# A change to a kernel

A Trainium2 kernel in raw Bass. Each change is traced through the code before it is run; then its result is given, and at the end why.

## The inputs

The reference program's inputs, by name, type and shape:

~~~text
x: float32 [1, 256, 512]
ctx_2048: float32 [1, 4096, 512]
L0_xattn_wq: float32 [512, 2048]
L0_xattn_wk: float32 [512, 512]
L0_xattn_wv: float32 [512, 512]
L0_xattn_wo: float32 [2048, 512]
L0_xattn_wk_ctx: float32 [512, 512]
L0_xattn_wv_ctx: float32 [512, 512]
L0_xattn_q_norm_w: float32 [128]
L0_xattn_k_norm_w: float32 [128]
L0_attn_W_in: float32 [2320, 512]
L0_attn_conv_w: float32 [1280, 4]
L0_attn_conv_b: float32 [1280]
L0_attn_dt_bias: float32 [16]
L0_attn_A_log: float32 [16]
L0_attn_D: float32 [16]
L0_attn_norm_weight: float32 [1024]
L0_attn_W_out: float32 [512, 1024]
L0_ffn_gate_w: float32 [512, 32]
L0_ffn_wg: float32 [32, 512, 192]
L0_ffn_wu: float32 [32, 512, 192]
L0_ffn_wd: float32 [32, 192, 512]
L0_ffn_sg: float32 [512, 384]
L0_ffn_su: float32 [512, 384]
L0_ffn_sd: float32 [384, 512]
~~~

## The kernel

This version passes the check below. Parts that the changes do not touch are left out, as marked.

~~~python
import numpy as np
import concourse.bass as bass
from concourse import mybir
F32 = mybir.dt.float32
F32R = mybir.dt.float32r
ALU = mybir.AluOpType
ACT = mybir.ActivationFunctionType
AX = mybir.AxisListType.X
P = 128
L, DM = 256, 512
TT = L // P
KD = DM // P
# ... lines 13 to 16 left out
REP = NH // NKV
TK = TC + L
KTILES = TK // P
NPAIR = KTILES // 2
CH = 512
NCHK = TC // CH + 1
# ... lines 23 to 27 left out
PIECE = 1024
# ... lines 29 to 34 left out
NEXP = 4
EXP_STEP = 1024
# ... lines 37 to 40 left out
DI, NS, MH, MP = 1024, 128, 16, 64
DX = DI + 2 * NS
DCONV = 4
PAD = DCONV - 1
NCT = DX // P
PAIRS = (8, 0, 2, 4, 6)
NE, FE, TOPK, FS = 32, 192, 6, 384
# ... lines 48 to 59 left out
    def take(self, name, shape, dtype=F32, parts=P):
        n = 4 * int(np.prod(shape))
        n = (n + 31) // 32 * 32
        assert self.used + n <= self.size, (name, self.used, n, self.size)
        t = self.nc.alloc_sbuf_tensor_at(name, [parts, *shape], dtype, offset=self.base + self.used)
        self.used += n
        return t
# ... lines 67 to 72 left out
    def wait_ge(self, sem, value):
        if self.seen.get(sem.name, 0) < value:
            self.seen[sem.name] = value
            self.e.wait_ge(sem, value)
class Plan:
# ... lines 78 to 122 left out
    def add(self, h, qt, c, bank=None):
        bank = self.next_bank() if bank is None else bank
# ... lines 125 to 151 left out
def build_program(nc, t):
    from contextlib import ExitStack
    ctx = ExitStack()
    with ctx:
        def sem(name):
            return ctx.enter_context(nc.semaphore(name))
# ... lines 158 to 165 left out
        bank = [ctx.enter_context(nc.psum_tensor(f"bank{i}", [P, 512], F32)) for i in range(8)]
# ... lines 167 to 169 left out
        keep = region["keep"]
        x_sb = keep.take("x_sb", [TT, DM])
        ident = keep.take("ident", [P])
# ... lines 173 to 176 left out
        stats = keep.take("stats", [TT, 6])
        moments = keep.take("moments", [TT, 2])
# ... lines 179 to 187 left out
        gate_w = keep.take("gate_w", [KD, NE])
# ... lines 189 to 235 left out
        w_xb = sp_.take("w_xb", [KD, 2 * NS + MH])
# ... lines 237 to 240 left out
        w_z = w_in.take("w_z", [KD, DI])
        w_xa = w_in.take("w_xa", [KD, DI])
        x_pad = m23.take("x_pad", [NCT, PAD + L])
        xc = m23.take("xc", [NCT, L])
        gate = m23.take("gate", [TT, DI])
        mv = region["s01"].again()
        w_out = mv.take("w_out", [DI // P, DM])
        decays = [mv.take(f"decays{i}", [MH, P]) for i in range(2)]
        mp = region["pt"].again()
        xdt = [mp.take(f"xdt{i}", [MH, MP]) for i in range(2)]
        state = mp.take("state", [DI])
        y = Region(nc, region["q"].base + 24576, 8192).take("y", [TT, DI])
        xD = Region(nc, region["v"].base + 24576, 8192).take("xD", [TT, DI])
        xds = Region(nc, region["k"].base + 5 * 6144, 4096).take("xds", [DI])
        ms = Region(nc, region["v"].base + 32768, 2048)
# ... lines 256 to 261 stand in the diff
        b_nat = keep.take("b_nat", [NS])
        junk = Region(nc, m23.base, 4096).take("junk", [DI])
        yT = Region(nc, m23.base + 4096, 8192).take("yT", [DI // P, L])
        ysum = keep.take("ysum", [TT, 1])
        yrs = keep.take("yrs", [TT, 1])
# ... lines 267 to 270 left out
        e_hl = [reg.take(f"e_hl{i}", [2, 3, 512], F32R) for i, reg in enumerate([hq, hq, hs, hs, fs])]
        over_xc = Region(nc, m23.base + 14464, 10240)
        fn = over_xc.take("fn", [TT, DM])
        fT = over_xc.take("fT", [KD, L])
        over_gate = Region(nc, m23.base + 24704, 8192)
        fT_parts = over_gate.take("fT_parts", [2, KD, L], F32R)
        fT_hl = [fT_parts[:, 0], fT_parts[:, 1]]
        comb = region["s01"].again().take("comb", [NE, L])
# ... lines 279 to 285 left out
        scores_x = fs.take("scores_x", [TT, NE + 2])
        replaced = fs.take("replaced", [TT, NE + 2])
        top = fs.take("top", [TT, 8])
        cw = fs.take("cw", [TT, NE])
        csum = fs.take("csum", [TT, 1])
        crec = fs.take("crec", [TT, 1])
        cT = fs.take("cT", [L], parts=NE)
        consts = sem("consts")
        ln_stat, ln_rstd, ln_out, ln_turned = sem("ln_stat"), sem("ln_rstd"), sem("ln_out"), sem("ln_turned")
# ... lines 295 to 297 left out
        x_in, sides_in, w_raw_in = sem("in_x"), sem("in_sides"), sem("in_w_raw")
        k_out, v_out = [sem(f"out_k{i}") for i in range(2)], [sem(f"out_v{i}") for i in range(2)]
        self_out = sem("out_self")
        k_in, v_in = [sem(f"in_k{i}_then_comb") for i in range(NPIECE)], [sem(f"in_v{i}_then_comb") for i in range(NPIECE)]
        small_in, w_xb_in = sem("in_small"), sem("in_w_xb")
        w_xa_in, w_z_in, w_out_in = sem("in_w_xa"), sem("in_w_z"), sem("in_w_out")
        e_in, c_out = ctx_in + first_in, sem("out_c")
        comb_in, comb_total = (k_in + v_in)[:NE // 4], 16 * NKV
        ctx_total = [16 * (NBATCH // NCR)] * NCR + [16] * BT
        out_sent = sem("out_x")
        wc_hi, wc_lo, ctx_hi, ctx_lo, ctx_proj = sem("wc_hi"), sem("wc_lo"), sem("ctx_hi"), sem("ctx_lo"), sem("ctx_proj")
        ksq_done, kssq_done, krs_done, kn_done = sem("ksq"), sem("kssq"), sem("krs"), sem("kn")
        v_hi, v_lo, k_turned, ks_hi, ks_lo, k_tail = sem("v_hi"), sem("v_lo"), sem("k_turned"), sem("ks_hi"), sem("ks_lo"), sem("k_tail")
        w_hi, w_lo, xnT_hi, xnT_lo, rope_done = sem("w_hi"), sem("w_lo"), sem("xnT_hi"), sem("xnT_lo"), sem("rope_done")
        own_proj, own_sq, own_ssq, own_rs, own_nm, own_rot = (sem("own_" + n) for n in ("proj", "sq", "ssq", "rs", "nm", "rot"))
        own_turned, own_hi, own_lo, vself_hi, vself_lo = (sem("own_" + n) for n in ("turned", "hi", "lo", "vhi", "vlo"))
        scored, maxed, nmax, expd, pturned = sem("scored"), sem("maxed"), sem("nmax"), sem("expd"), sem("pturned")
        p_hi, p_lo, pv, inv, spread, rden_done = sem("p_hi"), sem("p_lo"), sem("pv"), sem("inv"), sem("spread"), sem("rden_done")
        ho_sum = sem("ho_sum")
        ho, oT_hi, oT_lo = sem("ho"), sem("oT_hi"), sem("oT_lo")
        wo_hi_done, wo_lo_d, wo_lo_p, wo_done, x1 = sem("wo_hi_done"), sem("wo_lo_dve"), sem("wo_lo_pool"), sem("wo_done"), sem("x1")
        uT_done, ea_done, pads_w_out, zp, gated_z = (sem(n) for n in ("uT_done", "ea_done", "pads_w_out", "zp", "gated_z"))
# ... lines 320 to 325 stand in the diff
        gate_copied, gate_sum, up_copied, up_sum = sem("gate_copied"), sem("gate_sum"), sem("up_copied"), sem("up_sum")
        e_hi, e_lo, upped, silu, weighted, prod, act_hi, act_lo, downed, last_down, o_done = (
            sem(n) for n in ("e_hi", "e_lo", "upped", "silu", "weighted", "prod", "act_hi", "act_lo", "downed", "last_down", "o_done"))
        def own_index(n):
            return n if n < TT else n - TT
# ... lines 331 to 344 left out
                port.wait_ge(rden_done, prev[1] + 1)
        H15 = NH - 1
        BANK_X = {(0, 0): 2, (0, 1): 5, (1, 0): 7, (1, 1): 4}
        BANK_DEC = {(0, 0): (1, 3), (0, 1): (4, 6), (1, 0): (5, 1), (1, 1): (7, 0)}
        BANK_Y = {(0, 0): 3, (0, 1): 6, (1, 0): 6, (1, 1): 7}
# ... lines 350 to 355 stand in the diff
                for m, (a, w) in enumerate(PRODUCTS):
                    done = e.matmul(dst, lhs(a), rhs(w), start=first and m == 0, stop=last and m == 2)
                return done
            def turn_rows(n, tt, src):
                b = 6 + tt
                for k in range(KD):
                    done = e.transpose(bank[b][:, k * P:(k + 1) * P], src[:, tt, k * P:(k + 1) * P], ident[:, :])
                done.then_inc(ln_turned, 1)
            def project(i):
# ... lines 365 to 368 left out
                for k in range(KD):
                    for n, (a, w) in enumerate(PRODUCTS):
# ... lines 371 to 407 left out
            for i in range(NT):
# ... lines 409 to 416 left out
                n, half = step_of(i)
# ... lines 418 to 421 left out
            def score(s):
                h, qt, c, b = plan.chunks[s]
                g, lo = h // REP, c * CH
# ... lines 425 to 569 left out
            for tt in range(TT):
                b, span = 6 + tt, slice(tt * P, (tt + 1) * P)
# ... lines 572 to 575 left out
            e.transpose(bank[0][:, 0:P], xc[:, 8, 0:P], ident[:, :]).then_inc(gm_bt, 1)
            def x_rows(tt, c, bank_sem, bank_count):
                b, span = BANK_X[tt, c], slice(tt * P, (tt + 1) * P)
                pe.wait_ge(xc_done, 6 + 4 * c)
                pe.wait_ge(bank_sem, bank_count)
                for i in range(4):
                    done = e.transpose(bank[b][:, i * P:(i + 1) * P], xc[:, 4 * c + i, span], ident[:, :])
                done.then_inc(xt, 1)
            def decay_rows(tt, c, q, bank_sem, bank_count):
                b, h0 = BANK_DEC[tt, c][q], 8 * c + 4 * q
                pe.wait_ge(cs_done, 1)
                pe.wait_ge(bank_sem, bank_count)
                for i in range(4):
                    done = e.transpose(bank[b][:, i * P:(i + 1) * P], cs[:, tt, h0 + i:h0 + i + 1].to_broadcast([P, P]), ident[:, :])
                done.then_inc(drow, 1)
            def y_rows(tt, c, bank_sem, bank_count):
                b = BANK_Y[tt, c]
                pe.wait_ge(dmask, NUM[tt, c] + 1)
                pe.wait_ge(xr, 2 * NUM[tt, c] + 1)
                pe.wait_ge(bank_sem, bank_count)
                for i in range(8):
                    h = 8 * c + i
# ... lines 598 to 606 stand in the diff
            x_rows(1, 0, gq, 2)
# ... lines 608 to 614 stand in the diff
            decay_rows(1, 0, 1, dsub_d, 1)
            y_rows(0, 0, dsub_a, 1)
            x_rows(1, 1, dsub_d, 2)
# ... lines 618 to 629 stand in the diff
                pe.wait_ge(bank_sem, bank_count)
# ... lines 631 to 680 stand in the diff
                                 start=k == 0, stop=False)
                        done = e.matmul(bank[b][:, 0:L], w[:, 1, m, k * P:(k + 1) * P], fT_parts[:, 0, k, :], start=False, stop=k == KD - 1)
                    done.then_inc(upped, 1)
            def down(j):
# ... lines 685 to 691 stand in the diff
                    if j == NFT - 1:
                        done.then_inc(last_down, 1)
# ... lines 694 to 707 stand in the diff
            for j in range(NFT - DOWN_LAG, NFT):
                down(j)
# ... lines 710 to 718 stand in the diff
                e.tensor_scalar(write_to[:, tt, :], x_sb[:, tt, :], moments[:, tt, 0:1], rstd[:, tt, :], ALU.subtract, ALU.mult).then_inc(ln_out, 1)
            def rest_of_k(i):
                slot, s, tb = (i // BT) % 2, i % BT, 4 + i % 2
                dve.wait_ge(ks_hi, i + 1)
                hi_at, lo_at = (k_stage[slot][:, :, j, s * P:(s + 1) * P] for j in range(2))
                e.scalar_tensor_tensor(out=lo_at, in0=bank[tb][:, :].rearrange("p (g t) -> p g t", g=NKV), scalar=k_w[:, 0:1], in1=hi_at,
                                       op0=ALU.mult, op1=ALU.subtract).then_inc(ks_lo, 1)
            def after(i):
# ... lines 727 to 730 left out
                e.tensor_scalar(k_ssq[z][:, :], k_ssq[z][:, :], 1.0 / HD, 1e-6, ALU.mult, ALU.add).then_inc(kssq_done, 1)
                dve.wait_ge(v_hi, i + 1)
                e.tensor_tensor(v_stage[slot][:, :, 1, s, :], bank[2 + z][:, :].rearrange("p (g d) -> p g d", g=NKV), v_stage[slot][:, :, 0, s, :],
                                ALU.subtract).then_inc(v_lo, 1)
                dve.wait_ge(krs_done, i + 1)
                e.tensor_tensor(heads(k_normed[z][:, :]), heads(bank[z][:, :]), per_head(k_rs[z][:, :]), ALU.mult).then_inc(kn_done, 1)
# ... lines 737 to 741 left out
            def own_split(n):
# ... lines 743 to 746 left out
                src = bank[7][:, :].rearrange("p (h t) -> p h t", h=4)
                hi, lo = (k_self[0][:, :, to], k_self[1][:, :, to]) if c == 0 else (qT[j][:, 4 * (c - 2):4 * (c - 1), to] for j in range(2))
# ... lines 749 to 775 left out
            for i in range(NT):
# ... lines 777 to 790 left out
                n, half = step_of(i)
# ... lines 792 to 797 left out
            def evict(s):
                h, qt, c, b = plan.chunks[s]
                row, lo = 2 * (h % 2) + qt, c * CH
# ... lines 801 to 817 left out
            def maximum(h, qt):
                row, m = 2 * (h % 2) + qt, 2 * h + qt
# ... lines 820 to 879 left out
            bias = dt_bias[:, :].unsqueeze(1).to_broadcast([P, TT, MH])
# ... lines 881 to 886 left out
            def softplus_steps():
# ... lines 888 to 901 left out
                yield e.scalar_tensor_tensor(out=ac_, in0=ac_, scalar=1.0, in1=s_, op0=ALU.add, op1=ALU.mult).then_inc(dtc, 1)
                yield e.tensor_scalar(rl_, v_, 0.0, None, ALU.max).then_inc(dtc, 1)
                dve.wait_ge(dtc, 16)
                yield e.scalar_tensor_tensor(out=dt_, in0=ac_, scalar=2.0, in1=rl_, op0=ALU.mult, op1=ALU.add).then_inc(dtc, 1)
                dve.wait_ge(dtc, 17)
                dve.wait_ge(ea_done, 1)
                yield e.scalar_tensor_tensor(out=dA_, in0=dt_, scalar=-1.0, in1=ea2, op0=ALU.mult, op1=ALU.mult).then_inc(dtc, 1)
            softplus = softplus_steps()
            for n, lo in enumerate(PAIRS):
                dve.wait_ge(xpad_done, n + 1)
                dve.wait_ge(pads_w_out, 1)
                for j in range(DCONV):
                    for i in range(2):
                        ct, z = lo + i, 2 * (n % 2) + i
                        if j == 0:
                            if n >= 2:
                                dve.wait_ge(xc_done, 2 * (n - 2) + i + 1)
                            e.tensor_scalar(conv_acc[z][:, :], x_pad[:, ct, 0:L], conv_w[:, ct, 0:1], None, ALU.mult).then_inc(conv, 1)
                        else:
                            dve.wait_ge(conv, 8 * n + 2 * (j - 1) + i + 1)
                            e.scalar_tensor_tensor(out=conv_acc[z][:, :], in0=x_pad[:, ct, j:j + L], scalar=conv_w[:, ct, j:j + 1], in1=conv_acc[z][:, :],
# ... lines 923 to 932 stand in the diff
            def x_rows(tt, c):
                b, hh, cc = BANK_X[tt, c], slice(8 * c, 8 * c + 8), slice(c * 512, (c + 1) * 512)
                src = bank[b][:, :].rearrange("p (h d) -> p h d", h=8)
                dve.wait_ge(xt, NUM[tt, c] + 1)
                dve.wait_ge(dtc, 17)
                e.tensor_tensor(xdt[tt][:, hh, :], src, dtb[7][:, tt, hh].unsqueeze(2).to_broadcast([P, 8, MP]), ALU.mult).then_inc(xr, 1)
                dve.wait_ge(xp, 5)
                e.tensor_tensor(xD[:, tt, cc].rearrange("p (h d) -> p h d", h=8), src, d_all[:, hh].unsqueeze(2).to_broadcast([P, 8, MP]),
                                ALU.mult).then_inc(xr, 1)
            def decay_rows(tt, c):
# ... lines 943 to 951 stand in the diff
                dve.wait_ge(gq, tt + 1)
                e.tensor_tensor(decays[tt][:, hh, :], decays[tt][:, hh, :], g_m[tt][:, :].unsqueeze(1).to_broadcast([P, 8, P]), ALU.mult).then_inc(dmask, 1)
            def y_rows(tt, c):
                b, cc, n = BANK_Y[tt, c], slice(c * 512, (c + 1) * 512), NUM[tt, c]
                dve.wait_ge(ydiag, n + 1)
                if tt:
                    dve.wait_ge(xD1, c + 1)
                else:
                    dve.wait_ge(xr, 2 * n + 2)
                e.tensor_tensor(y[:, tt, cc], bank[b][:, :], xD[:, tt, cc], ALU.add).then_inc(yrow, 1)
# ... lines 962 to 990 stand in the diff
            decay_rows(1, 0)
            mask_rows(0, 1)
            y_rows(0, 0)
# ... lines 994 to 1033 stand in the diff
                e.max(top[:, tt, :], scores_x[:, tt, :]).then_inc(topk, 1)
            for tt in range(TT):
                dve.wait_ge(topk, 1 + tt)
                e.tensor_copy(top[:, tt, TOPK:8], scores_x[:, tt, NE:NE + 2]).then_inc(topk, 1)
            for tt in range(TT):
                dve.wait_ge(topk, 3 + tt)
                e.match_replace(replaced[:, tt, :], top[:, tt, :], scores_x[:, tt, :], -4.0).then_inc(topk, 1)
            for tt in range(TT):
                dve.wait_ge(topk, 5 + tt)
                e.tensor_scalar(replaced[:, tt, 0:NE], replaced[:, tt, 0:NE], -3.0, None, ALU.is_lt).then_inc(topk, 1)
            for tt in range(TT):
                dve.wait_ge(topk, 7 + tt)
                e.tensor_tensor(cw[:, tt, :], replaced[:, tt, 0:NE], scores_x[:, tt, 0:NE], ALU.mult).then_inc(topk, 1)
            for tt in range(TT):
                dve.wait_ge(topk, 9 + tt)
                e.reduce_sum(csum[:, tt, :], cw[:, tt, :], AX).then_inc(topk, 1)
            for tt in range(TT):
                dve.wait_ge(topk, 11 + tt)
                e.tensor_scalar(csum[:, tt, :], csum[:, tt, :], 1e-20, None, ALU.add).then_inc(topk, 1)
            for tt in range(TT):
                dve.wait_ge(topk, 13 + tt)
# ... lines 1055 to 1058 left out
            def sum_gate(j):
# ... lines 1060 to 1063 left out
                e.tensor_tensor(hid[z][0][:, :], gate_2[z][:, :], bank[GATE_UP[j % 3][0]][:, 0:L], ALU.add).then_inc(gate_sum, 1)
            def sum_up(j):
# ... lines 1066 to 1069 left out
                e.tensor_tensor(up_w[z][:, :], up_2[z][:, :], bank[GATE_UP[j % 3][1]][:, 0:L], ALU.add).then_inc(up_sum, 1)
            def gate_up(j):
# ... lines 1072 to 1075 left out
                    dve.wait_ge(silu, j + 1)
                dve.wait_ge(up_sum, j + 1)
                if j >= 2:
                    dve.wait_ge(act_lo, j - 1)
                e.tensor_tensor(hid[z][1][:, :], hid[z][0][:, :], up_w[z][:, :], ALU.mult).then_inc(prod, 1)
# ... lines 1081 to 1087 stand in the diff
                    rest_of_act(j - 1)
                sum_up(j)
# ... lines 1090 to 1096 stand in the diff
            for tt in range(TT):
                dve.wait_ge(last_down, tt + 1)
                e.tensor_tensor(fn[:, tt, :], x_sb[:, tt, :], bank[4 + tt][:, :], ALU.add).then_inc(o_done, 1)
        def act_program(e):
            act = Port(e)
            def split_ctx(i):
# ... lines 1103 to 1109 left out
                e.copy(ctx_hl[z][:, 0], ctx_raw[b % NCR][:, s]).then_inc(ctx_hi, 1)
            def main_of_k(i):
# ... lines 1112 to 1117 left out
                e.activation(k_stage[slot][:, :, 0, s * P:(s + 1) * P], bank[tb][:, :].rearrange("p (g t) -> p g t", g=NKV), ACT.Copy,
                             scale=k_w[:, 0:1]).then_inc(ks_hi, 1)
# ... lines 1120 to 1162 left out
            for i in range(NT):
# ... lines 1164 to 1174 left out
                n, half = step_of(i)
# ... lines 1176 to 1186 left out
            def exponential(p):
                h, qt, i = plan.parts[p]
                row, z = 2 * (h % 2) + qt, h % 2
                lo, hi = i * EXP_STEP, (i + 1) * EXP_STEP if i < NEXP - 1 else (NCHK - 1) * CH + keys_of(qt, NCHK - 1)
# ... lines 1191 to 1205 left out
            for h in range(NH):
                z = h % 2
                for kk in range(NPAIR):
# ... lines 1209 to 1224 left out
                    if kk == SPREAD_AT:
                        act.wait_ge(spread, h + 1)
                        e.copy(rden_all[z][:, :], bank[plan.spread_bank[h]][:, 0:L]).then_inc(rden_done, 1)
# ... lines 1228 to 1233 left out
            e.activation(ea[:, :], a_log[:, :], ACT.Exp).then_inc(ea_done, 1)
            for tt in range(TT):
                act.wait_ge(ln_turned, 3 + tt)
                e.copy(uT[:, :, tt * P:(tt + 1) * P], bank[6 + tt][:, :].rearrange("p (k t) -> p k t", k=KD)).then_inc(uT_done, 1)
            act.wait_ge(dtc, 2)
            e.activation(ex_, ac_, ACT.Exp, scale=-1.0).then_inc(dt_exp, 1)
            def gate_z(tt, c):
                act.wait_ge(zp, 2 * tt + c + 1)
# ... lines 1242 to 1250 stand in the diff
            gate_z(1, 0)
# ... lines 1252 to 1265 stand in the diff
                    done = e.activation(decays[tt][:, h0 + i, :], bank[b][:, i * P:(i + 1) * P], ACT.Relu, bias=cs[:, tt, h0 + i:h0 + i + 1], scale=-1.0)
                done.then_inc(dsub_a, 1)
                rows = decays[tt][:, h0:h0 + 4, :]
                act.wait_ge(dsub_a, d + 1)
                e.activation(rows, rows, ACT.Exp, scale=-1.0).then_inc(dec_e, 1)
            def scale_of_y(tt):
                act.wait_ge(yrow, 4 * tt + 4)
                act.wait_ge(zp, 4)
                act.wait_ge(xp, 5)
                e.activation(junk[:, :], y[:, tt, :], ACT.Square, accum_out=ysum[:, tt, :]).then_inc(ysq_done, 1)
            decay_rows(0, 0)
            decay_rows(0, 1)
            for c in range(2):
                act.wait_ge(st_yo, c + 1)
                e.copy(state[:, c * 512:(c + 1) * 512], bank[(0, 2)[c]][:, :]).then_inc(bnat_st, 1)
            decay_rows(1, 0)
            decay_rows(1, 1)
            scale_of_y(0)
            scale_of_y(1)
            def main_of_e(j):
                act.wait_ge(e_in[j % NRAW], ctx_total[j % NRAW] + 16 * (j // NRAW + 1))
                if j >= NHL:
                    act.wait_ge(downed, j - NHL + 1)
                e.copy(e_hl[j % NHL][:, 0], e_raw[j % NRAW][:, :, :]).then_inc(e_hi, 1)
            def tokens_turned(tt):
# ... lines 1291 to 1304 stand in the diff
                    act.wait_ge(gate_sum, j - 1)
                e.copy(gate_2[j % 2][:, :], bank[GATE_UP[j % 3][0]][:, L:2 * L]).then_inc(gate_copied, 1)
            def copy_up(j):
                act.wait_ge(upped, 2 * j + 2)
                if j >= 2:
                    act.wait_ge(up_sum, j - 1)
                e.copy(up_2[j % 2][:, :], bank[GATE_UP[j % 3][1]][:, L:2 * L]).then_inc(up_copied, 1)
# ... lines 1312 to 1314 left out
            def main_of_act(j):
# ... lines 1316 to 1318 left out
                e.copy(act_hl[j % 3][0][:, :], hid[j % 2][1][:, :]).then_inc(act_hi, 1)
# ... lines 1320 to 1328 left out
        def pool_program(e):
# ... lines 1330 to 1358 left out
            for i in range(NT):
# ... lines 1360 to 1369 left out
                n, half = step_of(i)
# ... lines 1371 to 1374 left out
            def finish_head(h):
                pool.wait_ge(oT_hi, h + 1)
                e.tensor_tensor(outT[1][:, h, :], head_out[h % 2][:, :], outT[0][:, h, :], ALU.subtract).then_inc(oT_lo, 1)
            def rest_of_wo(i):
                if i % 2:
                    pool.wait_ge(wo_hi_done, i + 1)
                    e.tensor_tensor(wo_lo[:, i, :], wo_sb[:, i, :], wo_hi[:, i, :], ALU.subtract).then_inc(wo_lo_p, 1)
# ... lines 1382 to 1390 left out
            for tt in range(TT):
                inverse_std(2 + tt, tt)
            e.memset(x_pad[:, :, 0:PAD], 0.0).then_inc(pads_w_out, 1)
            pool.wait_ge(w_out_in, 16)
            pool.wait_ge(small_in, 112)
# ... lines 1396 to 1410 stand in the diff
                ex0, ex1 = expert_parts(j)
                half = hid[j % 2][0]
                pool.wait_ge(silu, j + 1)
                pool.wait_ge(comb_in[ex0 // 4], comb_total + 16)
                pool.wait_ge(comb_in[ex1 // 4], comb_total + 16)
                if ex0 == ex1:
                    done = e.tensor_tensor(half[:, :], half[:, :], comb[:, ex0, :], ALU.mult)
                else:
                    for p0, ex in ((0, ex0), (H2, ex1)):
                        done = e.tensor_tensor(half[p0:p0 + H2, :], half[p0:p0 + H2, :], comb[p0:p0 + H2, ex, :], ALU.mult)
                done.then_inc(weighted, 1)
        def sp_program(e):
# ... lines 1423 to 1449 left out
            def load_k(g, i, lo=None, hi=None):
                lo, hi = lo or i * PIECE, hi or min((i + 1) * PIECE, TK)
                e.dma_start(kT[:, :, lo:hi].bitcast(F32), k_spill[g][:, :, lo:hi].rearrange("l p t -> p l t")).then_inc(k_in[i], 16)
            def load_v(g, i):
                lo, hi = i * PIECE // P, min((i + 1) * PIECE, TK) // P
# ... lines 1455 to 1475 left out
            for i in range(NT):
# ... lines 1477 to 1482 left out
                n, half = step_of(i)
# ... lines 1484 to 1500 left out
            for h in range(NH):
                for kk in range(NPAIR):
# ... lines 1503 to 1511 left out
                    if n >= 0:
                        h0, k0 = divmod(n, NPAIR)
# ... lines 1514 to 1592 left out
    a["w_out"] = tiles(i["L0_attn_W_out"].T)
# ... lines 1594 to 1597 left out
    a["gate_w"] = tiles(i["L0_ffn_gate_w"])
# ... lines 1599 to 1623 left out
~~~

## The check

Each version is built for the chip and then run in the instruction-level simulator with its race detector on. The run must end, and the outputs must be finite and agree with the reference within bounds. A version can fail by a data race, a semaphore race, a deadlock, NaN or inf, wrong values, a read of memory that it has not written, or a refusal by the build. The simulator fills memory that was never written with NaN and refuses most reads of bytes that still belong to an earlier tile. The race detector takes semaphore waits and drains, with what follows from them, as order. Queue order serves between TensorE's matmuls and transposes, except in the row-tile case below; on another engine it does not order a compute instruction's write after an earlier compute instruction's read, whatever the distance. It also counts as data races, when nothing orders them, two engines on one PSUM bank and 32-partition quadrant, reads included; two matmuls from different row tiles of one tiling mode into one bank and quadrant; and two Pool instructions in which different Q7 cores both read or both write the same 16 partitions, the cores being counted from each operand's start partition. A wait on an engine's compute instruction covers its earlier compute instructions. Most reads of SBUF or PSUM bytes last written under another tensor's name are refused, padding included.

## Change 1, to the kernel above

~~~diff
--- before.py
+++ after.py
@@ -256,6 +256,7 @@
         conv_acc = [(ms if i < 2 else mv).take(f"conv_acc{i}", [L]) for i in range(4)]
         dtb = [keep.take(f"dt{i}", [TT, MH]) for i in range(9)]
         cs = keep.take("cs", [TT, MH])
+        ncs = keep.take("ncs", [TT, MH])
         ecs = keep.take("ecs", [MH])
         dec0 = keep.take("dec0", [MH])
         g_m = [keep.take(f"g_m{i}", [P]) for i in range(2)]
@@ -320,6 +321,7 @@
         dt_mm, dtc, dt_exp, xp, xpad_done, conv, xc_done = (sem(n) for n in ("dt_mm", "dtc", "dt_exp", "xp", "xpad_done", "conv", "xc_done"))
         cs_done, gm_bt, gq, bnat_st, xt, xr = (sem(n) for n in ("cs_done", "gm_bt", "gq", "bnat_st", "xt", "xr"))
         dec_exp, drow, dsub_d, dsub_a, dec_e, dmask = (sem(n) for n in ("dec_exp", "drow", "dsub_dve", "dsub_act", "dec_e", "dmask"))
+        xds_state = sem("xds_state")
         xds_off, st_yo, ydiag, yrow, xD1 = (sem(n) for n in ("xds_off", "st_yo", "ydiag", "yrow", "xD1"))
         y_turned, yT_done, ysq_done, ys2, yrs_done, yp, x2 = (sem(n) for n in ("y_turned", "yT_done", "ysq_done", "ys2", "yrs_done", "yp", "x2"))
         fT_h, fT_l, rl_ct, sg_done, sent, topk = (sem(n) for n in ("fT_h", "fT_l", "rl_ct", "sg_done", "sent", "topk"))
@@ -350,6 +352,10 @@
         GATE_UP = ((0, 1), (2, 3), (6, 7))
         NUM = {(0, 0): 0, (0, 1): 1, (1, 0): 2, (1, 1): 3}
         v_, ex_, den2_, s_, s2_, ac_, rl_, dt_, dA_ = (d[:, :, :] for d in dtb)
+        def token_halves(tt):
+            return ((0, slice(0, KD)),) if tt == 0 else ((1, slice(0, 2)), (2, slice(2, KD)))
+        def token_bank(tt, n):
+            return bank[(6, 7, 6)[n]][:, :].rearrange("p (k t) -> p k t", k=KD)
         def pe_program(e):
             pe = Port(e)
             def three(dst, lhs, rhs, first=True, last=True):
@@ -598,9 +604,9 @@
                     done = e.matmul(bank[b][:, i * MP:(i + 1) * MP], decays[tt][:, h, :], xdt[tt][:, h, :], start=True, stop=True)
                 done.then_inc(ydiag, 1)
             x_rows(0, 0, xpad_done, 3)
+            decay_rows(0, 0, 0, xpad_done, 5)
             project_z(1, 1)
-            x_rows(0, 1, cs_done, 2)
-            decay_rows(0, 0, 0, xpad_done, 5)
+            x_rows(0, 1, cs_done, 3)
             decay_rows(0, 0, 1, gated_z, 3)
             decay_rows(0, 1, 0, gated_z, 4)
             decay_rows(0, 1, 1, gq, 1)
@@ -608,7 +614,7 @@
             for c in range(2):
                 b = (0, 2)[c]
                 pe.wait_ge(bnat_st, 1)
-                pe.wait_ge(xds_off, c + 1)
+                pe.wait_ge(xds_state, c + 1)
                 pe.wait_ge(xr, 2)
                 e.matmul(bank[b][:, :], b_nat[:, :], xds[:, c * 512:(c + 1) * 512], start=True, stop=True).then_inc(st_yo, 1)
             decay_rows(1, 0, 0, xr, 4)
@@ -618,12 +624,6 @@
             y_rows(0, 1, dsub_a, 2)
             decay_rows(1, 1, 0, xr, 6)
             decay_rows(1, 1, 1, bnat_st, 2)
-            for c in range(2):
-                b = (2, 5)[c]
-                pe.wait_ge(bnat_st, 3)
-                if c:
-                    pe.wait_ge(dsub_d, 3)
-                e.matmul(bank[b][:, :], xc[:, 9, P:2 * P], state[:, c * 512:(c + 1) * 512], start=True, stop=True).then_inc(st_yo, 1)
             def turn_y(tt, c, bank_sem, bank_count):
                 b = ((1, 3), (0, 2))[tt][c]
                 pe.wait_ge(yrow, 2 * NUM[tt, c] + 2)
@@ -631,50 +631,73 @@
                 for i in range(4):
                     done = e.transpose(bank[b][:, i * P:(i + 1) * P], y[:, tt, (4 * c + i) * P:(4 * c + i + 1) * P], ident[:, :])
                 done.then_inc(y_turned, 1)
-            def project_y(tt, half):
-                b = 4 + tt
+            turn_y(0, 0, dsub_a, 3)
+            for c in range(2):
+                b = (2, 5)[c]
+                pe.wait_ge(bnat_st, 3)
+                if c:
+                    pe.wait_ge(dsub_d, 3)
+                e.matmul(bank[b][:, :], xc[:, 9, P:2 * P], state[:, c * 512:(c + 1) * 512], start=True, stop=True).then_inc(st_yo, 1)
+            def project_y(tt, half, turn_between=None):
                 pe.wait_ge(yT_done, 2 * tt + half + 1)
-                for k in range(4 * half, 4 * half + 4):
-                    done = e.matmul(bank[b][:, :], yT[:, k, tt * P:(tt + 1) * P], w_out[:, k, :], start=k == 0, stop=k == DI // P - 1)
-                if half:
-                    done.then_inc(yp, 1)
+                if tt:
+                    pe.wait_ge(yT_done, 2)
+                for b, lo, n in ((4, 0, 512),) if tt == 0 else ((5, 0, 256), (3, 256, 256)):
+                    for k in range(4 * half, 4 * half + 4):
+                        if turn_between and k == 4 * half + 2:
+                            turn_between()
+                        done = e.matmul(bank[b][:, 0:n], yT[:, k, tt * P:(tt + 1) * P], w_out[:, k, lo:lo + n], start=k == 0, stop=k == DI // P - 1)
+                    if half:
+                        done.then_inc(yp, 1)
             def route_logits(tt):
-                pe.wait_ge(fT_l, 2 * tt + 2)
+                pe.wait_ge(fT_l, 4 * tt + 2)
                 pe.wait_ge(small_in, 112)
-                pe.wait_ge(yT_done, 2)
+                pe.wait_ge(x2, 1)
                 for k in range(KD):
-                    done = e.matmul(bank[3][:, tt * NE:(tt + 1) * NE], fT[:, k, tt * P:(tt + 1) * P], gate_w[:, k, :], start=k == 0, stop=k == KD - 1)
+                    done = e.matmul(bank[4][:, tt * NE:(tt + 1) * NE], fT[:, k, tt * P:(tt + 1) * P], gate_w[:, k, :], start=k == 0, stop=k == KD - 1)
                 done.then_inc(rl_ct, 1)
-            turn_y(0, 0, dsub_a, 3)
             turn_y(0, 1, yrow, 1)
             pe.wait_ge(pads_w_out, 9)
             pe.wait_ge(xr, 8)
             project_y(0, 0)
             y_rows(1, 0, yrow, 4)
             y_rows(1, 1, dsub_d, 4)
-            project_y(0, 1)
-            turn_y(1, 0, dsub_a, 4)
-            turn_y(1, 1, xds_off, 3)
-            pe.wait_ge(xds_off, 4)
+            project_y(0, 1, turn_between=lambda: turn_y(1, 0, dsub_a, 4))
+            turn_y(1, 1, xds_off, 1)
+            pe.wait_ge(xds_off, 2)
             project_y(1, 0)
             pe.wait_ge(ln_out, 5)
             pe.wait_ge(yrow, 6)
             turn_rows(4, 0, fn)
             project_y(1, 1)
             route_logits(0)
+            def up_half(tt):
+                w, span = e_hl[0], slice(tt * P, (tt + 1) * P)
+                pe.wait_ge(e_lo, 1)
+                pe.wait_ge(yT_done, 4)
+                for k0 in (0, 2):
+                    pe.wait_ge(fT_l, 3 + k0 // 2 if tt else 1)
+                    for m, b in enumerate(GATE_UP[0]):
+                        for k in (k0, k0 + 1):
+                            e.matmul(bank[b][:, :].rearrange("p (x t) -> p x t", x=2)[:, :, span], w[:, 0, m, k * P:(k + 1) * P],
+                                     fT_parts[:, :, k, span], start=k == 0, stop=False)
+                            done = e.matmul(bank[b][:, span], w[:, 1, m, k * P:(k + 1) * P], fT_parts[:, 0, k, span], start=False, stop=k == KD - 1)
+                        if tt and k0:
+                            done.then_inc(upped, 1)
+            up_half(0)
             pe.wait_ge(ln_out, 6)
             pe.wait_ge(yrow, 8)
-            turn_rows(5, 1, fn)
+            pe.wait_ge(fT_l, 2)
+            for n, ks in token_halves(1):
+                for k in range(KD)[ks]:
+                    done = e.transpose(token_bank(1, n)[:, k], fn[:, 1, k * P:(k + 1) * P], ident[:, :])
+            done.then_inc(ln_turned, 1)
+            up_half(1)
             def up(j):
                 w = e_hl[j % NHL]
                 pe.wait_ge(e_lo, j + 1)
-                pe.wait_ge(fT_l, 3)
                 if j >= 3:
                     pe.wait_ge(prod, j - 2)
-                else:
-                    pe.wait_ge(yT_done, 4)
-                    if j == 1:
-                        pe.wait_ge(sg_done, 1)
                 for m, b in enumerate(GATE_UP[j % 3]):
                     for k in range(KD):
                         e.matmul(bank[b][:, :].rearrange("p (x t) -> p x t", x=2), w[:, 0, m, k * P:(k + 1) * P], fT_parts[:, :, k, :],
@@ -685,7 +708,7 @@
                 w = e_hl[j % NHL]
                 pe.wait_ge(act_lo, j + 1)
                 if j == 0:
-                    pe.wait_ge(x2, 2)
+                    pe.wait_ge(x2, 3)
                     pe.wait_ge(topk, 19)
                 for tt in range(TT):
                     done = three(bank[4 + tt][:, :], lambda a: act_hl[j % 3][a][:, tt * P:(tt + 1) * P], lambda d: w[:, d, 2, :], j == 0, j == NFT - 1)
@@ -694,14 +717,15 @@
                 if j < NFT - 1:
                     done.then_inc(downed, 1)
             for j in range(NFT):
-                up(j)
-                if j == 0:
+                if j:
+                    up(j)
+                else:
                     route_logits(1)
                 if j == 1:
                     pe.wait_ge(topk, 18)
-                    pe.wait_ge(x2, 2)
+                    pe.wait_ge(x2, 3)
                     for tt in range(TT):
-                        done = e.transpose(bank[4][0:NE, tt * P:(tt + 1) * P], cw[:, tt, :], ident[:, :])
+                        done = e.transpose(bank[5][0:NE, tt * P:(tt + 1) * P], cw[:, tt, :], ident[:, :])
                     done.then_inc(rl_ct, 1)
                 if j >= DOWN_LAG:
                     down(j - DOWN_LAG)
@@ -710,9 +734,10 @@
         def dve_program(e):
             dve = Port(e)
             def layernorm(n, tt, write_to):
-                e.bn_stats(stats[:, tt, :], x_sb[:, tt, :]).then_inc(ln_stat, 1)
+                if n < 5:
+                    e.bn_stats(stats[:, tt, :], x_sb[:, tt, :]).then_inc(ln_stat, 1)
                 dve.wait_ge(ln_stat, 3 * n + 1)
-                e.bn_aggr(moments[:, tt, :], stats[:, tt, :]).then_inc(ln_stat, 1)
+                e.bn_aggr(moments[:, tt, :], stats[:, tt, :] if n < 5 else stats[:, :, :]).then_inc(ln_stat, 1)
                 dve.wait_ge(ln_stat, 3 * n + 2)
                 e.tensor_scalar(shifted[:, tt, :], moments[:, tt, 1:2], 1e-5, None, ALU.add).then_inc(ln_stat, 1)
                 dve.wait_ge(ln_rstd, n + 1)
@@ -923,10 +948,12 @@
                                                    op0=ALU.mult, op1=ALU.add).then_inc(conv, 1)
                     for _ in range((1, 1, 2, 0, 0)[n]):
                         next(softplus)
-            dve.wait_ge(dt_mm, 2)
-            e.tensor_copy(cs[:, :, :].rearrange("p t h -> p (t h)"), bank[5][:, 0:TT * MH]).then_inc(cs_done, 1)
-            dve.wait_ge(cs_done, 1)
-            e.tensor_tensor(dec0[:, :], bank[5][:, 64:64 + MH], cs[:, 0, :], ALU.subtract).then_inc(cs_done, 1)
+                    if n == len(PAIRS) - 1 and j == 1:
+                        dve.wait_ge(dt_mm, 2)
+                        e.tensor_copy(cs[:, :, :].rearrange("p t h -> p (t h)"), bank[5][:, 0:TT * MH]).then_inc(cs_done, 1)
+                        e.tensor_scalar(ncs[:, :, :].rearrange("p t h -> p (t h)"), bank[5][:, 0:TT * MH], -1.0, None, ALU.mult).then_inc(cs_done, 1)
+                        dve.wait_ge(cs_done, 1)
+                        e.tensor_tensor(dec0[:, :], bank[5][:, 64:64 + MH], cs[:, 0, :], ALU.subtract).then_inc(cs_done, 1)
             for tt in range(TT):
                 dve.wait_ge(gm_bt, tt + 1)
                 e.tensor_tensor(g_m[tt][:, :], bank[6 + tt][:, 0:P], upto[:, :], ALU.mult).then_inc(gq, 1)
@@ -943,9 +970,8 @@
                 b, h0 = BANK_DEC[tt, c][0], 8 * c
                 dve.wait_ge(drow, 2 * NUM[tt, c] + 1)
                 dve.wait_ge(cs_done, 1)
-                for i in range(4):
-                    done = e.tensor_scalar(decays[tt][:, h0 + i, :], bank[b][:, i * P:(i + 1) * P], cs[:, tt, h0 + i:h0 + i + 1], 0.0, ALU.subtract, ALU.min)
-                done.then_inc(dsub_d, 1)
+                e.tensor_tensor(decays[tt][:, h0:h0 + 4, :], bank[b][:, :].rearrange("p (h l) -> p h l", h=4),
+                                cs[:, tt, h0:h0 + 4].unsqueeze(2).to_broadcast([P, 4, P]), ALU.min).then_inc(dsub_d, 1)
             def mask_rows(tt, c):
                 hh = slice(8 * c, 8 * c + 8)
                 dve.wait_ge(dec_e, 2 * NUM[tt, c] + 2)
@@ -962,29 +988,34 @@
                 dve.wait_ge(yrow, 2 * n + 1)
                 dve.wait_ge(gated_z, 2 * tt + 2)
                 e.tensor_tensor(y[:, tt, cc], y[:, tt, cc], gate[:, tt, cc], ALU.mult).then_inc(yrow, 1)
-            def turn_y(tt):
-                for c in range(2):
-                    b = ((1, 3), (0, 2))[tt][c]
-                    dve.wait_ge(y_turned, 2 * tt + c + 1)
-                    dve.wait_ge(xc_done, 10)
-                    e.tensor_copy(yT[:, 4 * c:4 * c + 4, tt * P:(tt + 1) * P], bank[b][:, :].rearrange("p (k t) -> p k t", k=4)).then_inc(yT_done, 1)
+            def turn_y(tt, c):
+                b = ((1, 3), (0, 2))[tt][c]
+                dve.wait_ge(y_turned, 2 * tt + c + 1)
+                dve.wait_ge(xc_done, 10)
+                e.tensor_copy(yT[:, 4 * c:4 * c + 4, tt * P:(tt + 1) * P], bank[b][:, :].rearrange("p (k t) -> p k t", k=4)).then_inc(yT_done, 1)
             def scale_of_y(tt):
                 dve.wait_ge(ysq_done, tt + 1)
                 e.tensor_scalar(ysum[:, tt, :], ysum[:, tt, :], 1.0 / DI, 1e-5, ALU.mult, ALU.add).then_inc(ys2, 1)
             def second_sum(tt):
-                dve.wait_ge(yp, tt + 1)
-                dve.wait_ge(yrs_done, tt + 1)
-                e.scalar_tensor_tensor(out=x_sb[:, tt, :], in0=bank[4 + tt][:, :], scalar=yrs[:, tt, :], in1=x_sb[:, tt, :],
-                                       op0=ALU.mult, op1=ALU.add).then_inc(x2, 1)
+                if tt == 0:
+                    dve.wait_ge(yp, 1)
+                    dve.wait_ge(yrs_done, 1)
+                    e.scalar_tensor_tensor(out=x_sb[:, 0, :], in0=bank[4][:, :], scalar=yrs[:, 0, :], in1=x_sb[:, 0, :],
+                                           op0=ALU.mult, op1=ALU.add).then_inc(x2, 1)
+                    return
+                dve.wait_ge(yrs_done, 2)
+                dve.wait_ge(ln_stat, 15)
+                for i in range(2):
+                    cols = slice(256 * i, 256 * i + 256)
+                    dve.wait_ge(yp, 2 + i)
+                    e.scalar_tensor_tensor(out=x_sb[:, 1, cols], in0=bank[(5, 3)[i]][:, 0:256], scalar=yrs[:, 1, :], in1=x_sb[:, 1, cols],
+                                           op0=ALU.mult, op1=ALU.add).then_inc(x2, 1)
+                    dve.wait_ge(x2, 2 + i)
+                    done = e.bn_stats(stats[:, i, :], x_sb[:, 1, cols])
+                done.then_inc(ln_stat, 1)
             x_rows(0, 0)
             x_rows(0, 1)
             decay_rows(0, 0)
-            for c in range(2):
-                hh = slice(8 * c, 8 * c + 8)
-                dve.wait_ge(xr, 2 * c + 1)
-                dve.wait_ge(dec_exp, 1)
-                e.tensor_tensor(xds[:, c * 512:(c + 1) * 512].rearrange("p (h d) -> p h d", h=8), xdt[0][:, hh, :],
-                                dec0[:, hh].unsqueeze(2).to_broadcast([P, 8, MP]), ALU.mult).then_inc(xds_off, 1)
             decay_rows(0, 1)
             mask_rows(0, 0)
             x_rows(1, 0)
@@ -994,40 +1025,43 @@
             x_rows(1, 1)
             y_rows(0, 1)
             decay_rows(1, 1)
+            turn_y(0, 0)
             for c in range(2):
                 b, cc, hh = (2, 5)[c], slice(c * 512, (c + 1) * 512), slice(8 * c, 8 * c + 8)
                 dve.wait_ge(st_yo, c + 3)
+                dve.wait_ge(xds_state, 2)
                 dve.wait_ge(dec_exp, 2)
                 e.tensor_tensor(xds[:, cc].rearrange("p (h d) -> p h d", h=8), bank[b][:, :].rearrange("p (h d) -> p h d", h=8),
                                 ecs[:, hh].unsqueeze(2).to_broadcast([P, 8, MP]), ALU.mult).then_inc(xds_off, 1)
-            turn_y(0)
+            turn_y(0, 1)
             mask_rows(1, 0)
             mask_rows(1, 1)
             scale_of_y(0)
             y_rows(1, 0)
             y_rows(1, 1)
+            turn_y(1, 0)
+            scale_of_y(1)
             second_sum(0)
-            turn_y(1)
-            scale_of_y(1)
             def rest_of_e(j):
                 src, dst = e_raw[j % NRAW], e_hl[j % NHL]
                 dve.wait_ge(e_hi, j + 1)
                 e.tensor_tensor(dst[:, 1], src[:, :, :], dst[:, 0], ALU.subtract).then_inc(e_lo, 1)
             def tokens_turned(tt):
-                src = bank[6 + tt][:, :].rearrange("p (k t) -> p k t", k=KD)
                 sl = slice(tt * P, (tt + 1) * P)
-                dve.wait_ge(fT_h, tt + 1)
-                e.tensor_tensor(fT_hl[1][:, :, sl], src, fT_hl[0][:, :, sl], ALU.subtract).then_inc(fT_l, 1)
-                e.tensor_copy(fT[:, :, sl], src).then_inc(fT_l, 1)
+                for n, k in token_halves(tt):
+                    dve.wait_ge(fT_h, n + 1)
+                    e.tensor_tensor(fT_hl[1][:, k, sl], token_bank(tt, n)[:, k], fT_hl[0][:, k, sl], ALU.subtract).then_inc(fT_l, 1)
+                for n, k in token_halves(tt):
+                    e.tensor_copy(fT[:, k, sl], token_bank(tt, n)[:, k]).then_inc(fT_l, 1)
             dve.wait_ge(x2, 1)
             layernorm(4, 0, fn)
             rest_of_e(0)
             rest_of_e(1)
             tokens_turned(0)
             second_sum(1)
-            dve.wait_ge(x2, 2)
             layernorm(5, 1, fn)
             tokens_turned(1)
+            rest_of_e(2)
             dve.wait_ge(sg_done, 1)
             dve.wait_ge(sent, 2)
             for tt in range(TT):
@@ -1081,7 +1115,6 @@
             def rest_of_act(j):
                 dve.wait_ge(act_hi, j + 1)
                 e.tensor_tensor(act_hl[j % 3][1][:, :], hid[j % 2][1][:, :], act_hl[j % 3][0][:, :], ALU.subtract).then_inc(act_lo, 1)
-            rest_of_e(2)
             for j in range(NFT):
                 sum_gate(j)
                 if j:
@@ -1090,7 +1123,7 @@
                 gate_up(j)
                 if j == 0:
                     dve.wait_ge(rl_ct, 3)
-                    e.tensor_copy(cT[:, :], bank[4][0:NE, 0:L]).then_inc(topk, 1)
+                    e.tensor_copy(cT[:, :], bank[5][0:NE, 0:L]).then_inc(topk, 1)
                 if 1 <= j and j + 2 < NFT:
                     rest_of_e(j + 2)
             rest_of_act(NFT - 1)
@@ -1242,9 +1275,13 @@
                 e.activation(gate[:, tt, c * 512:(c + 1) * 512], bank[(3, 4)[c]][:, :], ACT.Silu).then_inc(gated_z, 1)
             gate_z(0, 0)
             gate_z(0, 1)
+            def pad_x(n):
+                act.wait_ge(xp, n + 1)
+                e.copy(x_pad[:, PAIRS[n]:PAIRS[n] + 2, PAD:], bank[n % 3][:, :].rearrange("p (c t) -> p c t", c=2)).then_inc(xpad_done, 1)
+            pad_x(0)
             for n, lo in enumerate(PAIRS):
-                act.wait_ge(xp, n + 1)
-                e.copy(x_pad[:, lo:lo + 2, PAD:], bank[n % 3][:, :].rearrange("p (c t) -> p c t", c=2)).then_inc(xpad_done, 1)
+                if n + 1 < len(PAIRS):
+                    pad_x(n + 1)
                 for i in range(2):
                     act.wait_ge(conv, 8 * n + 7 + i)
                     e.activation(xc[:, lo + i, :], conv_acc[2 * (n % 2) + i][:, :], ACT.Silu, bias=conv_b[:, lo + i:lo + i + 1]).then_inc(xc_done, 1)
@@ -1252,14 +1289,16 @@
             act.wait_ge(gm_bt, 3)
             e.copy(b_nat[:, :], bank[0][:, 0:P]).then_inc(bnat_st, 1)
             gate_z(1, 1)
-            act.wait_ge(cs_done, 2)
+            act.wait_ge(cs_done, 3)
             e.activation(dec0[:, :], dec0[:, :], ACT.Exp).then_inc(dec_exp, 1)
             e.activation(ecs[:, :], cs[:, 1, :], ACT.Exp).then_inc(dec_exp, 1)
             def decay_rows(tt, c):
                 d = NUM[tt, c]
                 act.wait_ge(dsub_d, d + 1)
-                rows = decays[tt][:, 8 * c:8 * c + 4, :]
-                e.activation(rows, rows, ACT.Exp, scale=1.0).then_inc(dec_e, 1)
+                for i in range(4):
+                    row = decays[tt][:, 8 * c + i, :]
+                    done = e.activation(row, row, ACT.Exp, bias=ncs[:, tt, 8 * c + i:8 * c + i + 1], scale=1.0)
+                done.then_inc(dec_e, 1)
                 h0, b = 8 * c + 4, BANK_DEC[tt, c][1]
                 act.wait_ge(drow, 2 * d + 2)
                 for i in range(4):
@@ -1291,14 +1330,18 @@
                 sl = slice(tt * P, (tt + 1) * P)
                 act.wait_ge(ln_turned, 5 + tt)
                 act.wait_ge(yrow, 8)
-                e.copy(fT_hl[0][:, :, sl], bank[6 + tt][:, :].rearrange("p (k t) -> p k t", k=KD)).then_inc(fT_h, 1)
+                for n, k in token_halves(tt):
+                    e.copy(fT_hl[0][:, k, sl], token_bank(tt, n)[:, k]).then_inc(fT_h, 1)
             main_of_e(0)
+            act.wait_ge(y_turned, 4)
+            act.wait_ge(yT_done, 3)
+            e.copy(yT[:, 4:8, P:2 * P], bank[2][:, :].rearrange("p (k t) -> p k t", k=4)).then_inc(yT_done, 1)
             main_of_e(1)
             tokens_turned(0)
+            main_of_e(2)
             tokens_turned(1)
             act.wait_ge(rl_ct, 2)
-            e.activation(scores_x[:, :, 0:NE], bank[3][:, 0:TT * NE].rearrange("p (t e) -> p t e", t=TT), ACT.Sigmoid).then_inc(sg_done, 1)
-            main_of_e(2)
+            e.activation(scores_x[:, :, 0:NE], bank[4][:, 0:TT * NE].rearrange("p (t e) -> p t e", t=TT), ACT.Sigmoid).then_inc(sg_done, 1)
             def copy_gate(j):
                 act.wait_ge(upped, 2 * j + 1)
                 if j >= 2:
@@ -1396,15 +1439,21 @@
             for k in range(DI // P):
                 e.tensor_tensor(w_out[:, k, :], w_out[:, k, :], nw[:, k:k + 1].to_broadcast([P, DM]), ALU.mult).then_inc(pads_w_out, 1)
             for c in range(2):
+                hh = slice(8 * c, 8 * c + 8)
+                pool.wait_ge(xr, 2 * c + 1)
+                pool.wait_ge(dec_exp, 1)
+                e.tensor_tensor(xds[:, c * 512:(c + 1) * 512].rearrange("p (h d) -> p h d", h=8), xdt[0][:, hh, :],
+                                dec0[:, hh].unsqueeze(2).to_broadcast([P, 8, MP]), ALU.mult).then_inc(xds_state, 1)
+            for c in range(2):
                 cc = slice(c * 512, (c + 1) * 512)
-                pool.wait_ge(xds_off, c + 3)
+                pool.wait_ge(xds_off, c + 1)
                 e.tensor_tensor(xD[:, 1, cc], xD[:, 1, cc], xds[:, cc], ALU.add).then_inc(xD1, 1)
             for tt in range(TT):
                 pool.wait_ge(ys2, tt + 1)
                 e.tensor_tensor(yrs[:, tt, :], ysum[:, tt, :], power[:, 0:1], ALU.pow).then_inc(yrs_done, 1)
             inverse_std(4, 0)
             inverse_std(5, 1)
-            pool.wait_ge(yp, 2)
+            pool.wait_ge(yp, 3)
             for i in range(2):
                 e.memset(scores_x[:, :, NE + i:NE + i + 1], -1.0 - i).then_inc(sent, 1)
             for j in range(NFS, NFT):
~~~

### Trace

1. The hunks, in order.
- `ncs` tile, semaphore `xds_state`, helpers `token_halves` and `token_bank` (banks 6, 7, 6).
- PE: `decay_rows(0, 0, 0)` earlier; `cs_done` 3; `xds_state` waits; state matmuls after `turn_y(0, 0)`; `project_y(1)` into banks 5 and 3; logits into bank 4; `up_half` in two token halves on banks 0 and 1; tile 1 transposed into banks 7 and 6; `up` loses waits; `x2` 3; `cw` into bank 5.
- DVE: split `bn_stats`; `cs`, `ncs`, `dec0` inside the conv loop; one `min` for decays; `turn_y` per half; `xds` product to Pool; `rest_of_e(2)` earlier.
- ACT: `pad_x` one ahead; Exp with bias `ncs`; a `yT` copy from bank 2; `main_of_e(2)` earlier; sigmoid from bank 4.
- Pool: `xds` product; `xds_off` renumbered; `yp` 3.

2. `up_half` and the written bits. `GATE_UP[0]` is banks 0 and 1. `up_half(0)`, k=0, `start=k == 0`, writes columns 0:128 and 256:384 of each bank and finishes k=0..3. `up_half(1)` starts again at k=0 on columns 128:256 and 384:512. Are two groups open at once? The Trainium skill, "PSUM — Partial Sum Buffer", says a first matmul clears the bits of the whole bank, not the data. Half 0 is complete before half 1 starts, so its sums stay readable; within a half the banks differ per m. `upped` rises twice, at `tt and k0`, for m=0 and m=1, matching `2 * j + 1` and `2 * j + 2`.

3. `upped` 1 fires after bank 0's last matmul; PE then writes bank 1. Earlier readers of banks 0, 1: `yT_done` 1 (bank 1), 3 (bank 0). `pe.wait_ge(yT_done, 4)` covers them provided the count is unambiguous.

4. `yT_done` now has two engines. DVE gives 1, 2, 3 at `turn_y(0, 0)`, `(0, 1)`, `(1, 0)`. ACT increments after `act.wait_ge(yT_done, 3)`, so its increment is always the fourth. `project_y(1, 0)` waits 3, `project_y(1, 1)` waits 4. Bank 2 is read by ACT after `y_turned` 4; PE's `turn_y(1, 1, xds_off, 1)` follows DVE's read of the state in bank 2. `up(1)` rewrites bank 2 after PE has seen `yT_done` 4. ACT's `yT` write over `x_pad` bytes follows DVE's `xc_done` 10 wait through `yT_done` 3.

5. Banks 5 and 3 in `project_y(1, half)`. Half 0 runs k=0..3 on bank 5, then on bank 3; half 1 runs k=4..7; separate banks, one start each. Bank 5 was read at `xds_off` 2, waited just before. Bank 3 was read by `turn_y(0, 1)`, `yT_done` 2, waited. `yp`: 1 for tile 0, 2 and 3 for tile 1. `second_sum(1)` reads bank 5 at `yp` 2, bank 3 at 3, giving `x2` 2, 3. `up(1)` writes banks 2, 3 with `sg_done` wait removed: who orders it after DVE's read of bank 3? PE waited `ln_out` 6, from `layernorm(5)`, later on DVE than `second_sum(1)`. That covers it.

6. Bank 4 logits. `route_logits(0)` waits `x2` 1, the read of bank 4 by `second_sum(0)`. `fT_l`: tile 0 gives 1, 2; tile 1 gives 3, 4 (lo parts), 5, 6 (copies); waits `4 * tt + 2` are 2 and 6. The sigmoid reads at `rl_ct` 2; `down(0)` waits `topk` 19, which follows `sg_done`. The `cw` transpose into bank 5 waits `x2` 3; `cT` is copied from bank 5 at `rl_ct` 3, and `down(0)` waits that `topk` 19.

7. Banks 7 and 6 for tile 1. Transposes: k=0,1 into bank 7 columns 0:256, k=2,3 into bank 6 columns 256:512, after `fT_l` 2 (bank 6 readers of tile 0; ACT's copy is covered through `fT_h` 1) and `yrow` 8. `ln_turned` reaches 6 once. ACT then copies bank 7 (`fT_h` 2), then bank 6 (`fT_h` 3). DVE reads bank 7 after `fT_h` 2, while ACT is on bank 6: different banks. DVE reads bank 6 after `fT_h` 3. `up(2)` writes banks 6, 7 after `route_logits(1)` waited `fT_l` 6. `up_half(1)` waits 3 for k=0,1 and 4 for k=2,3. No bank is shared in time.

8. `ln_stat`. `layernorm(4)` ends at 15. `second_sum(1)` waits 15 before overwriting `stats[:, 0]`, read by `bn_aggr` at 14. One increment on the second `bn_stats` gives 16 = 3·5+1, and covers the first. `stats[:, 1]` was last read by `layernorm(3)`, earlier than increment 15. `bn_aggr` over `stats[:, :, :]` merges two equal 256-column groups; the Trainium skill does not say how a 3-D operand is taken.

9. `cs_done`: `cs` 1, `ncs` 2, `dec0` 3. PE's `x_rows(0, 1, cs_done, 3)` overwrites bank 5 after all three reads. ACT waits 3 before using `ncs` and `dec0`. The block sits at n=4, j=1; `dtc` steps total 4·(1+1+2)=16 by n=2. It waits `dt_mm` 2 before conv 37..40 are issued. Could PE's `dt_mm` 2 wait on `xc_done` 9 or 10? The lines that increment `dt_mm` are left out.

10. Values. Old: exp(min(row − cs, 0)). New: exp(min(row, cs) − cs) through bias −cs. These agree; min ≤ cs keeps the exponent ≤ 0. The `tensor_tensor` has one PSUM input, legal. Each in-place Exp touches its own row after `dsub_d`; `dec_e` still rises twice per block.

11. PE order with `decay_rows(0, 0, 0, xpad_done, 5)` first: bank 1, last read by `pad_x(4)`; needs `cs_done` 1, not `project_z(1, 1)`. DVE reads bank 1 after `x_rows(0, 1)`, which needs `xt` 2 and `cs_done` 3. `pad_x(n + 1)` needs `xp` n+2; bank (n+1)%3 awaits no later pad. It writes other `x_pad` columns than the conv reads. No cycle shows.

12. `xds` on Pool. Inputs are SBUF, all from partition 0. Pool waits `xr` 1 and 3, the `xdt[0]` writes, and `dec_exp` 1. PE reads after `xds_state`. DVE overwrites `xds` after `st_yo` 3, which covers the readers at `st_yo` 1, 2, and `xds_state` 2. Pool's later read waits `xds_off` c+1. Pool first needs `w_out_in` and `small_in`, loads whose issue lines are left out.

13. Cycle check near `turn_y(0, 0)`. PE: waits `yrow` 2, `dsub_a` 3. DVE issues `yrow` 2 before `turn_y(0, 0)`. ACT's `dsub_a` 3 needs `dsub_d` 3, `drow` 6, both earlier. `bnat_st` 3 precedes it on ACT. `turn_between` runs `turn_y(1, 0, dsub_a, 4)` on bank 0 inside bank 4's group, needing `yrow` 6; DVE's `y_rows(1, 0)` needs `ydiag` 3 (earlier on PE) and `xD1` 1. DVE's `turn_y(1, 0)` precedes `second_sum(0)`; `yp` 1 does not depend on DVE's copy. `scale_of_y(1)` needs `yrow` 8, already issued.

14. `e_hl` timing. ACT: `main_of_e(0)`, the `yT` copy, `main_of_e(1)`, `tokens_turned(0)`, `main_of_e(2)`. PE's `project_y(1, 1)` waits for that copy, which waits behind `e_in[0]`, a load. DVE's `rest_of_e(0)`, `(1)` need only ACT. `main_of_e(2)` writes `e_hl[2]` in region `hs`, now after `ln_turned` 5 and `yrow` 8 rather than `rl_ct` 2. Does `hs` overlie `w_out`, read by `project_y(1, 1)`, which comes after `turn_rows(4)` on PE? `ln_turned` 5 does not cover those matmuls, nor `yT`. `e_hl[2]` has no `downed` wait if NHL > 2. The definition of `hs` is left out, so no overlap is shown.

15. `fT_parts` lies over `gate`, guarded by `yrow` 8; `up_half(0)` with `fT_l` 1 reads both parts of tile 0, all k. `scores_x` memsets wait `yp` 3, the last `w_out` read, renumbered correctly.

16. Weighing. Every printed wait count agrees with its increments, and no bank is met by two engines unordered. The riskiest new accesses are the ACT read of bank 2, closed by `act.wait_ge(yT_done, 3)` with `y_turned` 4, and `up(1)` on bank 3, closed by `pe.wait_ge(ln_out, 6)`. The early `main_of_e(2)` stays open only on unseen lines; a data race there is the likeliest fault. The forecast is a pass.

Verdict before the run: it passes the check (chance of passing: 62 in 100).

### Result

The version passed the check. It also gave the right result on a Trainium2 chip.

## Why change 1 passed

A near version failed with a data race:

~~~text
PsumBankConflict: PSUM bank conflict (core 0): DVE READ(bank5) and the earlier PE WRITE(bank5) both use PSUM bank 5, partitions 0-31, and nothing orders them: the earlier instruction is PE instruction #4441 and engine DVE is only synchronized with PE instructions through #4437.
Prior Instruction I-5699 :  PE Matmult out=[dt.float32@bank5_set+256:[[512, 128], [1, 256]]] in=[dt.float32@w_out_157_set+3840:[[4096, 128], [1, 256]], dt.float32@yT_187_set+1920:[[2048, 128], [1, 128]]] start_tensor_calc=False stop_tensor_calc=True tile_size=(128, 128) tile_position=(0, 0)  update:S[yp]++1
[cut]
~~~

From that version to this one (the hunks that bear on the fault; 4 others are left out):

~~~diff
--- before.py
+++ after.py
@@ -636,16 +640,16 @@
                 e.matmul(bank[b][:, :], xc[:, 9, P:2 * P], state[:, c * 512:(c + 1) * 512], start=True, stop=True).then_inc(st_yo, 1)
             def project_y(tt, half, turn_between=None):
-                b, last = 4 + tt, half == 1 and tt == TT - 1
                 pe.wait_ge(yT_done, 2 * tt + half + 1)
-                for lo, n in ((0, 256), (256, 256)) if last else ((0, 512),):
+                if tt:
+                    pe.wait_ge(yT_done, 2)
+                for b, lo, n in ((4, 0, 512),) if tt == 0 else ((5, 0, 256), (3, 256, 256)):
                     for k in range(4 * half, 4 * half + 4):
                         if turn_between and k == 4 * half + 2:
                             turn_between()
-                        done = e.matmul(bank[b][:, lo:lo + n], yT[:, k, tt * P:(tt + 1) * P], w_out[:, k, lo:lo + n],
-                                        start=k == 0, stop=k == DI // P - 1 and lo + n == 512)
+                        done = e.matmul(bank[b][:, 0:n], yT[:, k, tt * P:(tt + 1) * P], w_out[:, k, lo:lo + n], start=k == 0, stop=k == DI // P - 1)
                     if half:
                         done.then_inc(yp, 1)
             def route_logits(tt):
-                pe.wait_ge(fT_l, 2 * tt + 2)
+                pe.wait_ge(fT_l, 4 * tt + 2)
                 pe.wait_ge(small_in, 112)
                 pe.wait_ge(x2, 1)
@@ -1004,5 +1009,5 @@
                     cols = slice(256 * i, 256 * i + 256)
                     dve.wait_ge(yp, 2 + i)
-                    e.scalar_tensor_tensor(out=x_sb[:, 1, cols], in0=bank[5][:, cols], scalar=yrs[:, 1, :], in1=x_sb[:, 1, cols],
+                    e.scalar_tensor_tensor(out=x_sb[:, 1, cols], in0=bank[(5, 3)[i]][:, 0:256], scalar=yrs[:, 1, :], in1=x_sb[:, 1, cols],
                                            op0=ALU.mult, op1=ALU.add).then_inc(x2, 1)
                     dve.wait_ge(x2, 2 + i)
~~~

The exposed place is the split of `project_y(1, half)` into two 256-column halves, so that DVE can start `second_sum(1)` early. `yp` reaches 1 for tile 0, then 2 and 3 for the two halves of tile 1.

In the near version both halves went to `bank[5][:, lo:lo + n]`. DVE read `bank[5][:, cols]` for i=0 after `dve.wait_ge(yp, 2 + i)` = 2, while PE still had the four matmuls k=4..7 into columns 256:512 to run. The message fits: the write is at `bank5_set+256`, carries the `yp` increment, and is #4441, four past the synchronized #4437. The DVE instruction is cut from the message, but #4437 is the matmul that raises `yp` to 2, and the read for i=0 is the only printed DVE read of bank 5 between the waits for `yp` 2 and 3.

The deciding rule is in the message and in the Trainium skill, "PSUM — Partial Sum Buffer": two engines on one bank and quadrant collide even at disjoint columns.

The passing version writes `((5, 0, 256), (3, 256, 256))` and reads `bank[(5, 3)[i]][:, 0:256]`. The increment to 2 rides on the last matmul into bank 5, and the remaining four go to bank 3. Bank 3 is free because `pe.wait_ge(yT_done, 2)` covers DVE's `turn_y(0, 1)`; `up(1)` rewrites it only after `pe.wait_ge(ln_out, 6)`.

The trace in hindsight. Step 5 decided it: separate banks 5 and 3, read at `yp` 2 and 3, with bank 3 closed by `yT_done` 2 and `ln_out` 6. Step 16 ranked other accesses as riskiest and did not single out the bank split that the near version lacked. Steps 9, 12 and 14 rested on left-out lines. The result settles them for this version: no cycle through `dt_mm` 2, none through Pool's load waits, and no race reported for the earlier `main_of_e(2)` in `hs`. The doubt of step 8 about `bn_aggr` over `stats[:, :, :]` is settled by the right values in the simulator and on the chip.

To carry over. When a matmul output is split into column halves so that another engine can read the first half early, check that each half has its own PSUM bank, since disjoint columns of one bank and quadrant still collide. Check also that the newly borrowed bank has a wait covering its last reader and its next writer.
